# A change to a kernel

A Trainium2 kernel in raw Bass for eight cores. Each change is traced through the code before it is run; then its result is given, and at the end why.

## The inputs

From the reference program:

~~~python
kernel_name = 'mk_early_fusion_d2_tok_img768_r4_0912c6'
~~~

The reference program's inputs, by name, type and shape, before any split over the cores:

~~~text
x: float32 [32, 3, 64, 64]
txt: float32 [32, 77, 192]
L0_tok_W: float32 [192, 768]
L0_tok_b: float32 [192]
L0_attn_qkv_weight: float32 [576, 192]
L0_attn_qkv_bias: float32 [576]
L0_attn_proj_weight: float32 [192, 192]
L0_attn_proj_bias: float32 [192]
L0_ffn_gate_w: float32 [8, 192]
L0_ffn_shared_gate: float32 [2, 768, 192]
L0_ffn_shared_up: float32 [2, 768, 192]
L0_ffn_shared_down: float32 [2, 192, 768]
L0_ffn_routed_gate: float32 [8, 768, 192]
L0_ffn_routed_up: float32 [8, 768, 192]
L0_ffn_routed_down: float32 [8, 192, 768]
L1_attn_W_in: float32 [192, 1548]
L1_attn_conv_w: float32 [4, 1548]
L1_attn_theta_raw: float32 [1, 1, 12, 64, 1]
L1_attn_w_int_raw: float32 [1, 1, 6, 2, 64, 1]
L1_attn_decay_slopes: float32 [12]
L1_attn_score_scale: float32 [12]
L1_attn_score_bias: float32 [12]
L1_attn_phase_scale: float32 [12]
L1_attn_gated_norm_weight: float32 [1536]
L1_attn_W_readout: float32 [12, 128, 384]
L1_attn_W_gate: float32 [192, 1536]
L1_attn_W_out: float32 [2304, 192]
L1_ffn_ln1_g: float32 [192]
L1_ffn_ln1_b: float32 [192]
L1_ffn_qkv_w: float32 [576, 192]
L1_ffn_proj_w: float32 [192, 192]
L1_ffn_proj_b: float32 [192]
L1_ffn_ln2_g: float32 [192]
L1_ffn_ln2_b: float32 [192]
L1_ffn_gate_w: float32 [8, 192]
L1_ffn_gate_b: float32 [8]
L1_ffn_w1: float32 [8, 768, 192]
L1_ffn_b1: float32 [8, 768]
L1_ffn_w2: float32 [8, 192, 768]
L1_ffn_b2: float32 [8, 192]
~~~

## The kernel

This version passes the check below. Parts that the changes do not touch are left out, as marked.

~~~python
from contextlib import ExitStack, contextmanager
import numpy as np
import concourse.bass as bass
from concourse import mybir
F32 = mybir.dt.float32
BF16 = mybir.dt.bfloat16
I32 = mybir.dt.int32
ALU = mybir.AluOpType
ACT = mybir.ActivationFunctionType
X = mybir.AxisListType.X
NCORES = 8
BALL, NP_, NTXT, D = 32, 16, 77, 192
B = BALL // NCORES
L = NP_ + NTXT
T = B * L
TP = 124
TPG = 3
SPG = 4
GT = TP * TPG
G = T // GT
NTILE = T // TP
# ... lines 22 to 24 left out
HID, NE = 768, 8
IC = HID // 128
assert GT == SPG * L and G * GT == T and G == 1
class Core:
    def __init__(self, nc, ctx):
# ... lines 30 to 33 left out
        self.x0 = self.sb(ctx, "x0", [128, T])
        self.x1 = self.sb(ctx, "x1", [128, T])
# ... lines 36 to 39 left out
        self.eps6 = self.sb(ctx, "eps6", [128, 1])
        self.kbd = self.sb(ctx, "kbd", [128, HEADS // 4, SPG, 4, L])
        self.vo = self.sb(ctx, "vo", [L, SPG, HEADS, HD + 1])
        self.PS = ctx.enter_context(nc.psum_tensor("PS", [128, 8, 512], F32))
    def sb(self, ctx, name, shape, dt=F32):
        return ctx.enter_context(self.nc.sbuf_tensor(name, shape, dt))
# ... lines 46 to 58 left out
TTP = BALL * NTXT // NTT
# ... lines 60 to 62 left out
    at = first
# ... lines 64 to 89 left out
        rs_ready = k.sem(ctx, "em_rs_ready")
# ... lines 91 to 187 left out
def layernorm(k, tag, src, keep=None, gain=None, loads=None, add=None):
# ... lines 189 to 199 left out
        rs_ready = k.sem(ctx, tag + "rs_ready")
# ... lines 201 to 268 left out
        for dst, src in self.loads:
            sp.dma_start(dst, src).then_inc(self.w_in, 16)
def attention(k, tag, resid, aw, smooth=False, sync_work=None, pool_work=None):
    nc = k.nc
    NC = HEADS // 4
# ... lines 274 to 276 left out
    VA = HD + 1
    RING = 4
    with k.phase() as ctx:
        w0, w1, p0, p1 = aw.w0, aw.w1, aw.p0, aw.p1
        kbd, vo = k.kbd, k.vo
        qT = k.sb(ctx, tag + "qT", [128, NC, GT])
        P = k.sb(ctx, tag + "P", [L, RING, 4, L])
        PT = k.sb(ctx, tag + "PT", [L, RING, 4, L])
# ... lines 285 to 295 left out
        SB, KB, TB, TO, OB = (0, 1, 2), (3, 4, 5), (4, 5), 3, (6, 7)
        def after(e, sem, count):
            if count > 0:
                e.wait_ge(s[sem], count)
# ... lines 300 to 309 left out
        with nc.Block() as block:
# ... lines 311 to 440 left out
            def _(pe):
# ... lines 442 to 460 left out
                def turn(n):
# ... lines 462 to 466 left out
                    for j in range(4):
                        ins = pe.transpose(k.PS[0:L, TB[n % 2], j * L:(j + 1) * L], P[:, n % RING, j, :], k.ident[0:L, 0:L])
                    ins.then_inc(s["p_turned"], 1)
                def weigh(n):
# ... lines 471 to 474 left out
                    for j in range(4):
                        hd = 4 * c + j
                        ins = pe.matmul(result_of(u)[:, hd * VA:(hd + 1) * VA], PT[:, n % RING, j, :], vo[:, u, hd, :],
# ... lines 478 to 515 left out
class ExpertBuffers:
    def __init__(self, k, ctx, tag, up, down, n_up, gate, gate_b=None):
# ... lines 518 to 529 left out
        self.gate, self.gate_b = gate, gate_b
# ... lines 531 to 543 left out
        for dst, src in ((self.f0[:, h, :], self.up[e, 0:128, :]),
                         (self.f1[0:D1, h, :], self.up[e, 128:D, :]),
                         (self.f1[D1:2 * D1, h, :], self.up[e, 128:D, :]),
                         (self.fd[:, h, :].rearrange("p (c n) -> p c n", n=D),
                          self.down[e].rearrange("(c p) n -> p c n", p=128))):
            sp.dma_start(dst, src).then_inc(self.w_in[h], 16)
    def high(self, full, h, cols):
        return full[:, h, cols].bitcast(BF16)[:, 1::2]
    def low(self, po, e):
# ... lines 553 to 558 left out
def nc_sem(k, name):
    return k.nc.alloc_semaphore(name)
class Router:
# ... lines 562 to 591 left out
    def logits(self, pe):
        k, eb = self.k, self.eb
        pe.wait_ge(eb.gate_in, 16 * eb.n_gate)
        for t in range(NTILE):
# ... lines 596 to 598 left out
            ins = pe.matmul(y, k.x1[0:D1, c], eb.g1[:, :], start=False, stop=True)
# ... lines 600 to 624 left out
    def after(self, v, ins):
        self.done += 1
        ins.then_inc(self.step, 1)
        v.wait_ge(self.step, self.done)
    def shift(self, v):
        k, eb, lg = self.k, self.eb, self.lg
        for e in range(NE):
            ins = v.memset(self.rank[:, :, e], float(NE - e))
# ... lines 633 to 676 left out
def experts(k, tag, cw, n_exp, eb, gated, on_softmax, b1=None, b2=None, sync_more=None, pool_more=None):
# ... lines 678 to 680 left out
    NB = 3
# ... lines 682 to 690 left out
    with k.phase() as ctx:
# ... lines 692 to 705 left out
        def after(e, sem, count):
            if count > 0:
                e.wait_ge(sem, count)
        with nc.Block() as block:
# ... lines 710 to 726 left out
            def _(pe):
                def first(e, c):
# ... lines 729 to 739 left out
                    for q in range(NQ):
# ... lines 741 to 747 left out
                        ins = pe.matmul(y, rl[:, h, w], xr[:, :], start=False, stop=True)
                    ins.then_inc(up_mm, 1)
                def second(e, c):
# ... lines 751 to 757 left out
                    for j in range(TPG):
# ... lines 759 to 764 left out
                        ins = pe.matmul(y, lo[:, c % NB, t], dh, start=False, stop=(c == IC - 1 and j != 0))
# ... lines 766 to 780 left out
            def _(act):
# ... lines 782 to 785 left out
                for e in range(n_exp):
                    for c in range(IC):
# ... lines 788 to 792 left out
                        else:
                            act.activation(up_bank(n), up_bank(n), ACT.Gelu,
                                           bias=b1s[:, e * IC + c:e * IC + c + 1]).then_inc(hf_ready, 1)
# ... lines 796 to 801 left out
            def _(v):
                def add(e, j):
# ... lines 804 to 833 left out
KH, KQ, HH = 12, 6, 64
NKC = KH // 2
NQC = KQ // 2
NZ = 1 + NKC + 2 * NQC
KS = 4
EX = 3 * HH
# ... lines 840 to 843 left out
assert len(KV_AT) == NKC == 6 and len(Q_AT) == NQC and NZ == 13
def heads_of(c):
    return 4 * (c // 2) + c % 2, 4 * (c // 2) + 2 + c % 2
class MixerWeights:
    def __init__(self, k, ctx, tag, a):
        sb = lambda n, shape: k.sb(ctx, tag + n, shape)
        self.wi0 = sb("wi0", [128, NWI * 128])
# ... lines 851 to 857 stand in the diff
        self.nw = sb("nw", [128, KH])
        self.hp = sb("hp", [128, 8])
        self.tw = sb("tw", [128, L])
        self.ones = sb("ones", [128, L])
# ... lines 862 to 868 stand in the diff
                           (self.wg0[:, :], a["mm_wg"][0:128, :]), (self.wg1[:, :], a["mm_wg"][128:256, :])]
        self.loads = self.out_loads + self.in_loads + self.gate_loads
        self.w_in = nc_sem(k, tag + "w_in")
        self.small_in = nc_sem(k, tag + "small_in")
        self.readout_in = nc_sem(k, tag + "readout_in")
    def load_small(self, sp):
        for dst, src in self.small_loads:
            sp.dma_start(dst, src).then_inc(self.small_in, 16)
    def load_part(self, sp, part):
        for dst, src in (self.readout_loads, self.out_loads, self.in_loads, self.gate_loads)[part]:
# ... lines 879 to 892 stand in the diff
    s = {n: k.sem(ctx, "mm_" + n) for n in ("par_a", "par_v", "tw_a", "par_ready", "tw_ready")}
    def scalar(act):
        act.wait_ge(mw.small_in, 16 * len(mw.small_loads))
        act.activation(par[:, TH, :], par[:, TH, :], ACT.Sigmoid).then_inc(s["par_a"], 1)
        act.activation(par[:, PSA, :], par[:, PSC, :], ACT.Abs).then_inc(s["par_a"], 1)
        act.activation(par[:, STH, :], par[:, PSC, :], ACT.Sign).then_inc(s["par_a"], 1)
        act.activation(par[:, WINT, :], par[:, WINT, :], ACT.Exp).then_inc(s["par_a"], 1)
        act.activation(hp[:, 3:4], hp[:, 2:3], ACT.Abs).then_inc(s["tw_a"], 1)
        act.wait_ge(s["tw_a"], 1)
        act.activation(hp[:, 4:5], hp[:, 3:4], ACT.Exp, scale=-1.0).then_inc(s["tw_a"], 1)
        act.wait_ge(s["tw_a"], 2)
        act.activation(hp[:, 5:6], hp[:, 4:5], ACT.Ln, bias=1.0).then_inc(s["par_a"], 1)
        act.wait_ge(s["tw_ready"], 1)
        act.activation(tw[:, :], tw[:, :], ACT.Exp, scale=hp[:, 7:8]).then_inc(s["tw_a"], 1)
        act.wait_ge(s["par_ready"], 2)
# ... lines 908 to 913 stand in the diff
        v.scalar_tensor_tensor(hp[:, 6:7], hp[:, 2:3], 0.0, hp[:, 5:6], ALU.max, ALU.add).then_inc(s["par_v"], 1)
        v.wait_ge(s["par_v"], 3)
        v.reciprocal(par[:, TMP, :], par[:, TMP, :]).then_inc(s["par_v"], 1)
        v.tensor_scalar(hp[:, 7:8], hp[:, 6:7], -1.0, None, ALU.mult).then_inc(s["tw_ready"], 1)
        v.wait_ge(s["par_v"], 4)
        v.scalar_tensor_tensor(par[:, WINT, :], par[:, WINT, :], float(HH) ** -0.5, par[:, TMP, :], ALU.mult, ALU.mult).then_inc(s["par_v"], 1)
        v.scalar_tensor_tensor(par[:, NSTH, :], par[:, TH, :], -1.0, par[:, STH, :], ALU.mult, ALU.mult).then_inc(s["par_v"], 1)
        v.tensor_scalar(par[:, CBIAS, :], par[:, TH, :], -1.0, float(np.pi / 2), ALU.mult, ALU.add).then_inc(s["par_ready"], 1)
# ... lines 922 to 924 left out
def memory_mixer(k, tag, mw):
    nc = k.nc
    NWO = 3 * NKC
    LAST = NKC - 1
    with k.phase() as ctx:
        wi0, wi1, wg0, wg1, wr, wo, cwt = mw.wi0, mw.wi1, mw.wg0, mw.wg1, mw.wr, mw.wo, mw.cwt
        par, hp, tw, ones, mean = mw.par, mw.hp, mw.tw, mw.ones, mw.mean
# ... lines 932 to 965 stand in the diff
        def loaded(e):
            e.wait_ge(mw.w_in, 16 * len(mw.loads))
        with nc.Block() as block:
            @block.sync
            def _(sp):
                sp.dma_start(sel[:, :, :, :], mw.sel_dram).then_inc(s["sel_in"], 16)
            @block.tensor
# ... lines 973 to 979 stand in the diff
                            pe.matmul(conv_out(0), wi0[:, wc], k.x0[:, t], start=(q == 0), stop=False)
                            ins = pe.matmul(conv_out(0), wi1[:, wc], k.x1[:, t], start=False, stop=(q == SPG - 1))
                        ins.then_inc(s["z_mm"], 1)
                        return
# ... lines 984 to 1030 stand in the diff
                        ins = pe.matmul(k.PS[:, RB, j * TP:(j + 1) * TP], rs[0:TP, j:j + 1].to_broadcast([TP, 128]),
# ... lines 1032 to 1037 stand in the diff
                        t = slice(j * TP, (j + 1) * TP)
# ... lines 1039 to 1059 stand in the diff
            @block.scalar
            def _(act):
# ... lines 1062 to 1077 stand in the diff
                def softplus_end():
                    act.wait_ge(s["sp_a"], 2)
# ... lines 1080 to 1169 stand in the diff
            def _(v):
                loaded(v)
# ... lines 1172 to 1178 stand in the diff
                        ins = v.scalar_tensor_tensor(zs[:, :, q:L], ps[:, :, 0:L - q], cwt[:, m, KS - 1 - q:KS - q], zs[:, :, q:L],
# ... lines 1180 to 1186 stand in the diff
                    v.scalar_tensor_tensor(st[:, :], st[:, :], 0.0, sa[:, :], ALU.max, ALU.add).then_inc(s["sp_v"], 1)
                    v.wait_ge(s["sp_v"], 1)
                    v.tensor_tensor(st[:, :], st[:, :], tw[:, :], ALU.mult).then_inc(s["sp_v"], 1)
                    v.wait_ge(s["sp_v"], 2)
                    v.tensor_scalar(pw[:, :], st[:, :], 1e-4, 5000.0, ALU.max, ALU.min).then_inc(s["sp_v"], 1)
                    v.wait_ge(s["sp_v"], 3)
                    v.tensor_tensor_scan(pd[:, :], ones[:, :], pw[:, :], 0.0, ALU.mult, ALU.add).then_inc(s["den_v"], 1)
                    v.wait_ge(s["den_v"], 1)
                    v.tensor_scalar(pd[:, :], pd[:, :], 1e-4, None, ALU.max).then_inc(s["den_v"], 1)
                    v.wait_ge(s["den_v"], 2)
                    v.reciprocal(iv[:, :], pd[:, :]).then_inc(s["den_v"], 1)
                    v.wait_ge(s["den_v"], 3)
                    v.wait_ge(s["wk_set"], 1)
# ... lines 1200 to 1245 stand in the diff
                def values(c):
                    v.wait_ge(s["th_ready"], 2 * c + 1)
# ... lines 1248 to 1271 stand in the diff
                v.wait_ge(s["rt_ready"], 1)
                v.reciprocal(rs[0:TP, :], rt[0:TP, :]).then_inc(s["rs_ready"], 1)
                scaled(0)
                for c in range(NKC):
                    if c + 1 < NKC:
                        scaled(c + 1)
                    values(c)
                v.wait_ge(s["wo_mm"], NWO)
                for j in range(TPG):
                    h = k.H[:, j * D:(j + 1) * D]
# ... lines 1282 to 1304 stand in the diff
        mw = MixerWeights(k, ctx, "mm_", a)
        with ExitStack() as part:
            eb = ExpertBuffers(k, part, "ex1_", a["ex1_up"], a["ex1_down"], 2 * HID, a["rt1_gate"])
            cw = k.sb(part, "cw1", [TP, NTILE * (NE + 2)])
            aw = AttentionWeights(k, part, "at1_", a["at1_w"], a["at1_proj"])
# ... lines 1310 to 1351 left out
def layout(x):
# ... lines 1353 to 1360 left out
    def full(w, last=None):
        rows = np.zeros((256,) + w.shape[1:], w.dtype)
        rows[0:D] = w
        if last is not None:
            rows[D] = last
        return rows
# ... lines 1367 to 1376 left out
    gate = np.concatenate([x["L0_ffn_routed_gate"], x["L0_ffn_shared_gate"]])
# ... lines 1378 to 1395 left out
    a["mm_wi"] = full(np.concatenate([each.reshape(D, SPG * 128), w[:, 1:].reshape(D, (NZ - 1) * 128)], axis=1))
    w = chunks(x["L1_attn_conv_w"])
    w[:, 0] = np.tile(w[:, 0, 0:32], (1, SPG))
    a["mm_cw"] = w.transpose(2, 1, 0)
    ph = np.repeat(x["L1_attn_phase_scale"], HH)
    a["mm_par"] = np.stack([x["L1_attn_theta_raw"].reshape(-1)[pair], x["L1_attn_w_int_raw"].reshape(-1)[pair],
                            ph[pair]]).transpose(2, 0, 1)
# ... lines 1403 to 1415 stand in the diff
    a["mm_wo"] = np.concatenate([by_chunk[:, :, :128], rest], axis=1).reshape(3 * NKC, 128, D).transpose(1, 0, 2)
    a["c_sel"] = np.zeros((128, NKC, SPG, 128), np.float32)
    for c in range(NKC):
        for i, h in enumerate(heads_of(c)):
            for q in range(SPG):
                a["c_sel"][32 * q + h, c, q, HH * i:HH * i + HH] = 1
    a["c_dist"] = np.tile((MAXLEN - 1 - np.arange(L)).astype(np.float32), (128, 1))
# ... lines 1423 to 1430 left out
    half = NTILE
# ... lines 1432 to 1440 left out
def kernel(**inputs):
# ... lines 1442 to 1445 left out
    for core in range(NCORES):
        order = np.roll(np.arange(BALL), -core * B)
# ... lines 1448 to 1455 left out
~~~

## The check

Each version is built for the chip and then run in the instruction-level simulator with its race detector on. The run must end, and the outputs must be finite and agree with the reference within bounds. A version can fail by a data race, a semaphore race, a deadlock, NaN or inf, wrong values, a read of memory that it has not written, or a refusal by the build. The simulator fills memory that was never written with NaN and refuses most reads of bytes that still belong to an earlier tile. The race detector takes semaphore waits and drains, with what follows from them, as order. Queue order serves between TensorE's matmuls and transposes, except in the row-tile case below; on another engine it does not order a compute instruction's write after an earlier compute instruction's read, whatever the distance. It also counts as data races, when nothing orders them, two engines on one PSUM bank and 32-partition quadrant, reads included; two matmuls from different row tiles of one tiling mode into one bank and quadrant; and two Pool instructions in which different Q7 cores both read or both write the same 16 partitions, the cores being counted from each operand's start partition. A wait on an engine's compute instruction covers its earlier compute instructions. Most reads of SBUF or PSUM bytes last written under another tensor's name are refused, padding included.

## Change 1, to the kernel above

~~~diff
--- before.py
+++ after.py
@@ -851,7 +851,8 @@
         self.wi1 = sb("wi1", [128, NWI * 128])
         self.wg0 = sb("wg0", [128, KH * 128])
         self.wg1 = sb("wg1", [128, KH * 128])
-        self.wr = sb("wr", [128, KH, 2 * EX])
+        self.wr = sb("wr", [128, NKC, 2, 2 * EX])
+        self.half = sb("half", [128, 2])
         self.wo = sb("wo", [128, 3 * NKC, D])
         self.cwt = sb("cwt", [128, NZ, KS])
         self.par = sb("par", [128, 8, NKC])
@@ -862,7 +863,7 @@
         self.mean = sb("mean", [128, 1])
         self.sel_dram = a["c_sel"]
         self.small_loads = [(self.par[:, 0:3, :], a["mm_par"]), (self.hp[:, 0:3], a["mm_hp"]), (self.tw[:, :], a["c_dist"])]
-        self.readout_loads = [(self.nw[:, :], a["mm_nw"]), (self.wr[:, :, :], a["mm_wr"])]
+        self.readout_loads = [(self.nw[:, :], a["mm_nw"]), (self.wr[:, :, :, :], a["mm_wr"])]
         self.out_loads = [(self.wo[:, :, :], a["mm_wo"])]
         self.in_loads = [(self.wi0[:, :], a["mm_wi"][0:128, :]), (self.wi1[:, :], a["mm_wi"][128:256, :])]
         self.gate_loads = [(self.cwt[:, :, :], a["mm_cw"]),
@@ -879,14 +880,15 @@
             sp.dma_start(dst, src).then_inc(self.readout_in if part == 0 else self.w_in, 16)
     def scale(self, po):
         po.wait_ge(self.readout_in, 16 * len(self.readout_loads))
-        for hd in range(KH):
-            val, gate = ((0, 128), (320, 384)), ((128, 320),)
-            if hd % 4 < 2:
-                val, gate = ((0, 128), (256, 320)), ((128, 256), (320, 384))
-            for a, b in val:
-                po.tensor_scalar(self.wr[:, hd, a:b], self.wr[:, hd, a:b], self.nw[:, hd:hd + 1], 0.5, ALU.mult, ALU.mult)
-            for a, b in gate:
-                po.tensor_scalar(self.wr[:, hd, a:b], self.wr[:, hd, a:b], self.nw[:, hd:hd + 1], None, ALU.mult)
+        for c in range(NKC):
+            for part in range(2):
+                w = self.wr[:, c, part, :]
+                weight = self.nw[:, 2 * c + part:2 * c + part + 1]
+                po.tensor_scalar(w[:, 0:128], w[:, 0:128], weight, 0.5, ALU.mult, ALU.mult)
+                po.tensor_scalar(w[:, 128:256], w[:, 128:256], weight, None, ALU.mult)
+                for i in range(2):
+                    at = slice(256 + 64 * i, 320 + 64 * i)
+                    po.tensor_scalar(w[:, at], w[:, at], weight, self.half[:, i:i + 1], ALU.mult, ALU.mult)
 TH, WINT, PSC, TMP, PSA, STH, CBIAS, NSTH = range(8)
 def mixer_setup(k, ctx, mw):
     par, hp, tw = mw.par, mw.hp, mw.tw
@@ -908,6 +910,9 @@
     def vector(v):
         v.memset(mw.ones[:, :], 1.0)
         v.memset(mw.mean[:, :], 1.0 / (KH * 2 * HH))
+        for i in range(2):
+            v.memset(mw.half[64 * i:64 * i + 64, i:i + 1], 0.5)
+            v.memset(mw.half[64 * i:64 * i + 64, 1 - i:2 - i], 1.0)
         v.wait_ge(s["par_a"], 5)
         v.tensor_scalar(par[:, TH, :], par[:, TH, :], 2.999, 0.001, ALU.mult, ALU.add).then_inc(s["par_v"], 1)
         v.tensor_scalar(par[:, TMP, :], par[:, WINT, :], 1e-6, None, ALU.add).then_inc(s["par_v"], 1)
@@ -932,34 +937,46 @@
         sb = lambda n, *shape: k.sb(ctx, tag + n, [128, *shape])
         sel = sb("sel", NKC, SPG, 128)
         zz = sb("zz", NKC, 2, GT)
-        zq = sb("zq", NKC, GT)
+        zq = sb("zq", NQC, 2, GT)
         r = sb("r", NKC, GT)
         dd = sb("dd", NKC, GT)
         f = sb("f", 3, 2, GT)
         yg = sb("yg", NKC, 2, GT)
-        cs, ri = sb("cs", 2, 2, GT), sb("ri", 2, 2, GT)
+        cs = sb("cs", 2, 2, GT)
+        zw = sb("zw", 2, GT)
         ma, mb = sb("ma", 2, GT), sb("mb", 2, GT)
         sq = sb("sq", 2, 2, GT)
         z0, st, sa, pw, pd, iv = (sb(n, L) for n in ("z0", "st", "sa", "pw", "pd", "iv"))
         wk = sb("wk", 2, L)
         ms, rt, rs = (sb(n, NTILE) for n in ("ms", "rt", "rs"))
         yr, gr = dd, r
-        names = ("sel_in", "z_mm", "tap_a", "tap_v", "z_taken", "z_ready", "q_ready", "az_ready", "d_ready", "sp_a", "sp_ready",
-                 "sp_v", "den_v", "wk_set", "wk_ready", "r_a", "r_ready", "e_ready", "inv_ready", "bc_mm", "trig_ready",
-                 "csw_ready", "rot_ready", "run_v", "prod_ready", "f_ready", "g_mm", "g_ready", "h_ready", "sq_ready",
-                 "ssq_mm", "ms_ready", "rt_ready", "rs_ready", "rsb_mm", "ro_mm", "kept", "gs_ready", "th_ready", "y_ready", "wo_mm")
+        gt = k.kbd[:, :, :, :, :].rearrange("p c s j l -> p (c s j l)").rearrange("p (c i n) -> p c i n", c=NKC, i=2)
+        names = ("sel_in", "z_mm", "tap_a", "tap_v", "z_taken", "z0_ready", "z_ready", "q_ready", "n_ready", "az_ready", "d_ready",
+                 "sp_a", "sp_ready", "sp_v", "den_v", "wk_set", "wk_ready", "r_a", "r_ready", "e_ready", "inv_ready", "late_v",
+                 "late_ready", "w_mm", "rt_mm", "trig_ready", "zw_ready", "aw_ready", "rot_ready", "run_v", "prod_ready", "f_ready",
+                 "g_mm", "g_ready", "h_ready", "sq_ready", "ssq_mm", "ms_ready", "rt_ready", "rs_ready", "rsb_mm", "ro_mm", "kept",
+                 "gs_ready", "th_ready", "y_ready", "wo_mm")
         s = {n: k.sem(ctx, tag + n) for n in names}
-        CB = (0, 1, 6, 7, 0, 1, 6, 7, 0, 1, 0, 1, 0)
-        CBPREV = tuple(max((j for j in range(m) if CB[j] == CB[m]), default=-1) for m in range(NZ))
-        BC, GB, RO, SS, RB, OB = (2, 6), (4, 5), (0, 1), 4, 2, (4, 5)
+        ORDER = (1, 2, 3, 4, 5, 0, 6, 7, 8, 9, 10, 11, 12)
+        PLACE = {m: i for i, m in enumerate(ORDER)}
+        CB = (0, 1, 6, 7, 0, 1, 6, 7, 0, 1, 6, 7, 6)
+        CBPREV = tuple(max((j for j in range(i) if CB[j] == CB[i]), default=-1) for i in range(NZ))
+        GB = (4, 5, 4, 5, 4, 0, 1, 5, 4, 0, 1, 5)
+        GBPREV = tuple(max((j for j in range(g) if GB[j] == GB[g]), default=-1) for g in range(2 * NKC))
+        EARLY = 4
+        WB, RT, RO, SS, RB, OB = 2, 3, (0, 4), 7, 2, (4, 5)
         out_tile = lambda j: k.PS[0:TP, OB[j // 2], (j % 2) * D:(j % 2 + 1) * D]
-        conv_out = lambda m: k.PS[:, CB[m], 0:(L if m == 0 else GT)]
+        conv_out = lambda m: k.PS[:, CB[PLACE[m]], 0:(L if m == 0 else GT)]
         def zdst(m):
-            return z0[:, :] if m == 0 else zz[:, m - 1, 0, :] if m <= NKC else zq[:, m - 1 - NKC, :]
-        def spread(c, what):
-            return k.PS[:, BC[c % 2] + what, 0:GT]
+            if m == 0:
+                return z0[:, :]
+            if m <= NKC:
+                return zz[:, m - 1, 0, :]
+            return zq[:, (m - 1 - NKC) // 2, 1 - (m - 1 - NKC) % 2, :]
         def squares_out(c, j):
             return k.PS[0:TP, SS, 400 + c * NTILE + j:401 + c * NTILE + j]
+        def read_out(n):
+            return k.PS[:, RO[n % 2]:RO[n % 2] + 2, 0:GT]
         def after(e, sem, count):
             if count > 0:
                 e.wait_ge(s[sem], count)
@@ -973,7 +990,7 @@
             def _(pe):
                 loaded(pe)
                 def conv(m):
-                    after(pe, "z_taken", CBPREV[m] + 1)
+                    after(pe, "z_taken", CBPREV[PLACE[m]] + 1)
                     if m == 0:
                         for q in range(SPG):
                             wc, t = slice(q * 128, (q + 1) * 128), slice(q * L, (q + 1) * L)
@@ -984,47 +1001,49 @@
                     wc = slice((m + SPG - 1) * 128, (m + SPG) * 128)
                     pe.matmul(conv_out(m), wi0[:, wc], k.x0[:, :], start=True, stop=False)
                     pe.matmul(conv_out(m), wi1[:, wc], k.x1[:, :], start=False, stop=True).then_inc(s["z_mm"], 1)
-                def spread_weights(c):
+                def gate(g):
+                    after(pe, "g_ready", GBPREV[g] + 1)
+                    if GB[g] in CB:
+                        pe.wait_ge(s["z_taken"], max(i for i in range(NZ) if CB[i] == GB[g]) + 1)
+                    wc = slice(g * 128, (g + 1) * 128)
+                    y = k.PS[:, GB[g], 0:GT]
+                    pe.matmul(y, wg0[:, wc], k.x0[:, :], start=True, stop=False)
+                    pe.matmul(y, wg1[:, wc], k.x1[:, :], start=False, stop=True).then_inc(s["g_mm"], 1)
+                def spread(c, what):
+                    if what == 0:
+                        if c == 0:
+                            pe.wait_ge(s["sel_in"], 16)
+                            pe.wait_ge(s["wk_ready"], 2)
+                        after(pe, "zw_ready", c)
+                    else:
+                        after(pe, "run_v", 2 * c)
+                    for q in range(SPG):
+                        ins = pe.matmul(k.PS[:, (WB, RT)[what], q * L:(q + 1) * L], sel[:, c, q, :], wk[:, what, :], start=True, stop=True)
+                    ins.then_inc(s[("w_mm", "rt_mm")[what]], 1)
+                def squares(c):
                     if c == 0:
-                        pe.wait_ge(s["sel_in"], 16)
-                        pe.wait_ge(s["wk_ready"], 2)
-                    else:
-                        after(pe, "run_v", 2 * (c - 1))
-                        after(pe, "z_taken", 9)
-                    for q in range(SPG):
-                        for what in range(2):
-                            ins = pe.matmul(spread(c, what)[:, q * L:(q + 1) * L], sel[:, c, q, :], wk[:, what, :], start=True, stop=True)
-                    ins.then_inc(s["bc_mm"], 1)
-                def gates(c):
-                    after(pe, "h_ready", c)
-                    for i, hd in enumerate(heads_of(c)):
-                        wc = slice(hd * 128, (hd + 1) * 128)
-                        y = k.PS[:, GB[i], 0:GT]
-                        pe.matmul(y, wg0[:, wc], k.x0[:, :], start=True, stop=False)
-                        pe.matmul(y, wg1[:, wc], k.x1[:, :], start=False, stop=True).then_inc(s["g_mm"], 1)
-                def squares(c):
+                        pe.wait_ge(s["z_taken"], NZ)
                     pe.wait_ge(s["sq_ready"], 2 * c + 2)
                     for j in range(NTILE):
                         for i in range(2):
                             ins = pe.matmul(squares_out(c, j), sq[:, c % 2, i, j * TP:(j + 1) * TP], mean[:, :],
                                             start=(i == 0), stop=(i == 1))
                     ins.then_inc(s["ssq_mm"], 1)
-                def readout(c, i, q):
-                    n = 6 * c + 3 * i + q
+                def readout(c, q):
+                    n = 3 * c + q
                     if n == 0:
                         pe.wait_ge(s["z_taken"], NZ)
-                    if n >= 2:
-                        pe.wait_ge(s["kept"], kept_by(n - 2))
-                    pe.matmul(k.PS[:, RO[n % 2], 0:GT], wr[:, heads_of(c)[i], q * 128:(q + 1) * 128], f[:, c % 3, i, :],
-                              start=True, stop=True).then_inc(s["ro_mm"], 1)
-                def readouts(c):
-                    pe.wait_ge(s["h_ready"], c + 1)
-                    for i in range(2):
-                        for q in range(3):
-                            readout(c, i, q)
-                        if c == LAST and i == 0:
-                            squares(LAST - 1)
-                            squares(LAST)
+                        pe.wait_ge(s["g_ready"], 2 * NKC)
+                    if q == 0:
+                        pe.wait_ge(s["h_ready"], c + 1)
+                    after(pe, "kept", n - 1)
+                    for part in range(2):
+                        for i in range(2):
+                            rows = slice(64 * i, 64 * i + 64)
+                            ins = pe.matmul(k.PS[:, RO[n % 2] + i, 0:GT], wr[rows, c, part, q * 128:(q + 1) * 128],
+                                            f[rows, c % 3, part, :], start=(part == 0), stop=(part == 1))
+                            if part == 1:
+                                ins.then_inc(s["ro_mm"], 1)
                 def spread_scale():
                     pe.wait_ge(s["rs_ready"], 1)
                     for j in range(NTILE):
@@ -1032,6 +1051,8 @@
                                         k.ident[0:TP, 0:TP], start=True, stop=True)
                     ins.then_inc(s["rsb_mm"], 1)
                 def out_product(c, q):
+                    if c == 0 and q == 0:
+                        pe.wait_ge(s["kept"], 3 * NKC)
                     pe.wait_ge(s["y_ready"], 2 * c + (1, 1, 2)[q])
                     n = 3 * c + q
                     for j in range(TPG):
@@ -1039,21 +1060,44 @@
                         y = yg[:, c, q, t] if q < 2 else gr[:, c, t]
                         ins = pe.matmul(out_tile(j), y, wo[:, n, :], start=(n == 0 and j != 1), stop=(n == NWO - 1 and j != 0))
                     ins.then_inc(s["wo_mm"], 1)
-                for m in range(1 + NKC + 2):
+                conv(1)
+                conv(2)
+                conv(3)
+                gate(0)
+                conv(4)
+                conv(5)
+                gate(1)
+                conv(0)
+                conv(6)
+                gate(2)
+                conv(7)
+                conv(8)
+                gate(3)
+                gate(4)
+                conv(9)
+                spread(0, 0)
+                spread(0, 1)
+                for m in (10, 11, 12):
                     conv(m)
-                gates(0)
-                spread_weights(0)
-                for m in range(9, NZ):
-                    conv(m)
+                for g in (5, 6, 7, 8):
+                    gate(g)
+                spread(1, 0)
+                for g in (9, 10, 11):
+                    gate(g)
+                spread(1, 1)
                 for c in range(NKC):
-                    if c + 1 < NKC:
-                        spread_weights(c + 1)
-                        pe.wait_ge(s["h_ready"], c + 1)
-                        if c >= 1:
-                            squares(c - 1)
-                        gates(c + 1)
-                    readouts(c)
-                spread_scale()
+                    readout(c, 0)
+                    if c == LAST:
+                        squares(c)
+                    readout(c, 1)
+                    if c == LAST:
+                        spread_scale()
+                    readout(c, 2)
+                    if c + 2 < NKC:
+                        spread(c + 2, 0)
+                        spread(c + 2, 1)
+                    if c < LAST:
+                        squares(c)
                 for c in range(NKC):
                     for q in range(3):
                         out_product(c, q)
@@ -1062,16 +1106,16 @@
                 act.preload_act_table(ACT.Silu)
                 loaded(act)
                 def tap(m):
-                    act.wait_ge(s["z_mm"], m + 1)
+                    act.wait_ge(s["z_mm"], PLACE[m] + 1)
                     act.activation(zdst(m), conv_out(m), ACT.Copy, scale=cwt[:, m, KS - 1:KS]).then_inc(s["tap_a"], 1)
                 def silu(m):
-                    act.wait_ge(s["z_taken"], m + 1)
-                    act.activation(zdst(m), zdst(m), ACT.Silu).then_inc(s["z_ready" if m <= NKC else "q_ready"], 1)
-                def magnitude(c):
-                    act.wait_ge(s["z_ready"], c + 2)
-                    act.activation(zz[:, c, 1, :], zz[:, c, 0, :], ACT.Abs).then_inc(s["az_ready"], 1)
+                    act.wait_ge(s["z_taken"], PLACE[m] + 1)
+                    act.activation(zdst(m), zdst(m), ACT.Silu).then_inc(s["z0_ready" if m == 0 else "z_ready" if m <= NKC else "q_ready"], 1)
+                def gate(g):
+                    act.wait_ge(s["g_mm"], g + 1)
+                    act.activation(gt[:, g // 2, g % 2, :], k.PS[:, GB[g], 0:GT], ACT.Silu).then_inc(s["g_ready"], 1)
                 def softplus_start():
-                    act.wait_ge(s["z_ready"], 1)
+                    act.wait_ge(s["z0_ready"], 1)
                     act.activation(st[:, :], z0[:, :], ACT.Identity, scale=hp[:, 0:1], bias=hp[:, 1:2]).then_inc(s["sp_a"], 1)
                     act.wait_ge(s["sp_a"], 1)
                     act.activation(sa[:, :], st[:, :], ACT.Abs).then_inc(s["sp_a"], 1)
@@ -1080,90 +1124,101 @@
                     act.activation(sa[:, :], sa[:, :], ACT.Exp, scale=-1.0).then_inc(s["sp_a"], 1)
                     act.wait_ge(s["sp_a"], 3)
                     act.activation(sa[:, :], sa[:, :], ACT.Ln, bias=1.0).then_inc(s["sp_ready"], 1)
-                def divisor(c):
-                    act.wait_ge(s["az_ready"], c + 1)
-                    act.activation(r[:, c, :], zz[:, c, 1, :], ACT.Ln, scale=par[:, PSA, c:c + 1], bias=1.0).then_inc(s["r_a"], 1)
-                def inverse(c):
+                def divide(c):
+                    act.wait_ge(s["d_ready"], c + 1)
+                    act.activation(r[:, c, :], dd[:, c, :], ACT.Ln, scale=-1.0).then_inc(s["r_a"], 1)
                     act.wait_ge(s["r_a"], c + 1)
                     act.activation(r[:, c, :], r[:, c, :], ACT.Exp, scale=-1.0).then_inc(s["r_ready"], 1)
                 def trig(c):
-                    act.wait_ge(s["inv_ready"], c + 1)
-                    after(act, "rot_ready", c - 1)
+                    if c < EARLY:
+                        act.wait_ge(s["inv_ready"], c + 1)
+                    else:
+                        act.wait_ge(s["late_ready"], c - EARLY + 1)
+                    after(act, "prod_ready", c - 1)
                     act.activation(cs[:, c % 2, 0, :], r[:, c, :], ACT.Sin, scale=par[:, TH, c:c + 1], bias=par[:, CBIAS, c:c + 1])
                     act.activation(cs[:, c % 2, 1, :], r[:, c, :], ACT.Sin, scale=par[:, NSTH, c:c + 1],
                                    bias=par[:, STH, c:c + 1]).then_inc(s["trig_ready"], 1)
-                def gate(c):
-                    for i in range(2):
-                        y = k.PS[:, GB[i], 0:GT]
-                        act.wait_ge(s["g_mm"], 2 * c + i + 1)
-                        act.activation(y, y, ACT.Silu).then_inc(s["g_ready"], 1)
+                def magnitude(c):
+                    act.wait_ge(s["zw_ready"], c + 1)
+                    act.activation(zw[:, 1, :], zw[:, 0, :], ACT.Abs).then_inc(s["aw_ready"], 1)
                 def square(c):
                     act.wait_ge(s["h_ready"], c + 1)
                     after(act, "ssq_mm", c - 1)
                     for i in range(2):
                         act.activation(sq[:, c % 2, i, :], f[:, c % 3, i, :], ACT.Square).then_inc(s["sq_ready"], 1)
-                def keep(c):
-                    for i in range(2):
-                        for q, dst in ((0, zz), (1, yg)):
-                            n = 6 * c + 3 * i + q
-                            act.wait_ge(s["ro_mm"], n + 1)
-                            act.activation(dst[:, c, i, :], k.PS[:, RO[n % 2], 0:GT], ACT.Copy).then_inc(s["kept"], 1)
-                        n = 6 * c + 3 * i + 2
-                        low, high = slice(0, 64), slice(64, 128)
-                        vals, gts, to = ((low, high, low), (high, low, high))[i]
-                        act.wait_ge(s["ro_mm"], n + 1)
-                        act.activation(yr[to, c, :], k.PS[vals, RO[n % 2], 0:GT], ACT.Copy).then_inc(s["kept"], 1)
-                        act.activation(gr[to, c, :], k.PS[gts, RO[n % 2], 0:GT], ACT.Copy).then_inc(s["kept"], 1)
+                def keep(c, q):
+                    n = 3 * c + q
+                    act.wait_ge(s["ro_mm"], 2 * n + 2)
+                    if q < 2:
+                        act.activation((zz, yg)[q][:, c, :, :], read_out(n), ACT.Copy).then_inc(s["kept"], 1)
+                        return
+                    for i, (vals, gates) in enumerate(((slice(0, 64), slice(64, 128)), (slice(64, 128), slice(0, 64)))):
+                        to = slice(64 * i, 64 * i + 64)
+                        act.activation(yr[to, c, :], k.PS[vals, RO[n % 2] + i, 0:GT], ACT.Copy)
+                        ins = act.activation(gr[to, c, :], k.PS[gates, RO[n % 2] + i, 0:GT], ACT.Copy)
+                    ins.then_inc(s["kept"], 1)
                 def tanh(c):
                     act.wait_ge(s["gs_ready"], 2 * c + 1)
                     act.activation(yg[:, c, :, :], yg[:, c, :, :], ACT.Tanh, scale=0.5).then_inc(s["th_ready"], 1)
                     act.wait_ge(s["gs_ready"], 2 * c + 2)
                     act.activation(gr[:, c, :], gr[:, c, :], ACT.Tanh, scale=0.5).then_inc(s["th_ready"], 1)
-                for m in range(1 + NKC):
-                    tap(m)
-                    if m >= 1:
-                        silu(m - 1)
-                    if m == 2:
-                        softplus_start()
-                    if m >= 3:
-                        magnitude(m - 3)
-                silu(NKC)
-                magnitude(NKC - 2)
-                magnitude(NKC - 1)
+                tap(1)
+                tap(2)
+                silu(1)
+                tap(3)
+                silu(2)
+                gate(0)
+                tap(4)
+                silu(3)
+                tap(5)
+                silu(4)
+                gate(1)
+                tap(0)
+                silu(5)
+                tap(6)
+                silu(0)
+                softplus_start()
+                gate(2)
+                silu(6)
+                tap(7)
                 act.preload_act_table_set("natural_log_exp_and_others")
                 softplus_end()
-                tap(7)
                 for c in range(NKC):
-                    divisor(c)
-                    inverse(c)
-                    if c == 1:
-                        tap(8)
+                    if 8 + c < NZ:
+                        tap(8 + c)
+                    divide(c)
                 act.preload_act_table(ACT.Silu)
+                trig(0)
+                magnitude(0)
                 silu(7)
-                trig(0)
                 silu(8)
                 trig(1)
-                gate(0)
-                tap(9)
-                tap(10)
+                for g in (3, 4, 5, 6):
+                    gate(g)
                 silu(9)
-                tap(11)
                 silu(10)
-                tap(12)
+                magnitude(1)
+                gate(7)
+                gate(8)
                 silu(11)
                 silu(12)
+                for g in (9, 10, 11):
+                    gate(g)
                 for c in range(NKC):
-                    if 1 <= c < NKC - 1:
-                        trig(c + 1)
                     square(c)
-                    if c + 1 < NKC:
-                        gate(c + 1)
-                    else:
+                    if c == LAST:
                         act.preload_act_table(ACT.Sqrt)
-                    keep(c)
-                act.wait_ge(s["ms_ready"], 1)
-                act.activation(rt[0:TP, :], ms[0:TP, :], ACT.Sqrt, bias=k.eps6[0:TP, :]).then_inc(s["rt_ready"], 1)
-                act.preload_act_table(ACT.Tanh)
+                    keep(c, 0)
+                    if c == LAST:
+                        act.wait_ge(s["ms_ready"], 1)
+                        act.activation(rt[0:TP, :], ms[0:TP, :], ACT.Sqrt, bias=k.eps6[0:TP, :]).then_inc(s["rt_ready"], 1)
+                        act.preload_act_table(ACT.Tanh)
+                    if c + 2 < NKC:
+                        trig(c + 2)
+                    keep(c, 1)
+                    keep(c, 2)
+                    if c + 2 < NKC:
+                        magnitude(c + 2)
                 for c in range(NKC):
                     tanh(c)
             @block.vector
@@ -1172,7 +1227,8 @@
                 v.memset(wk[:, 1, 0:1], 0.0).then_inc(s["wk_set"], 1)
                 def taps(m):
                     n = 1 if m == 0 else SPG
-                    v.wait_ge(s["tap_a"], m + 1)
+                    at = PLACE[m]
+                    v.wait_ge(s["tap_a"], at + 1)
                     zs = zdst(m).rearrange("p (s l) -> p s l", s=n)
                     ps = conv_out(m).rearrange("p (s l) -> p s l", s=n)
                     for q in range(1, KS):
@@ -1180,7 +1236,7 @@
                                                      ALU.mult, ALU.add)
                         if q < KS - 1:
                             ins.then_inc(s["tap_v"], 1)
-                            v.wait_ge(s["tap_v"], 2 * m + q)
+                            v.wait_ge(s["tap_v"], 2 * at + q)
                     ins.then_inc(s["z_taken"], 1)
                 def weights():
                     v.wait_ge(s["sp_ready"], 1)
@@ -1200,46 +1256,50 @@
                     v.tensor_tensor(wk[:, 0, :], pw[:, :], iv[:, :], ALU.mult).then_inc(s["wk_ready"], 1)
                     v.tensor_tensor(wk[:, 1, 1:L], pd[:, 0:L - 1], iv[:, 1:L], ALU.mult).then_inc(s["wk_ready"], 1)
                 def weighted(c):
+                    v.wait_ge(s["w_mm"], c + 1)
+                    v.wait_ge(s["z_ready"], c + 1)
+                    after(v, "rot_ready", c)
+                    v.scalar_tensor_tensor(zw[:, 0, :], zz[:, c, 0, :], par[:, WINT, c:c + 1], k.PS[:, WB, 0:GT],
+                                           ALU.mult, ALU.mult).then_inc(s["zw_ready"], 1)
+                def refine(c):
+                    at = c - EARLY
+                    v.wait_ge(s["r_ready"], c + 1)
+                    v.wait_ge(s["d_ready"], c + 1)
+                    v.tensor_tensor(dd[:, c, :], dd[:, c, :], r[:, c, :], ALU.mult).then_inc(s["late_v"], 1)
+                    v.wait_ge(s["late_v"], at + 1)
+                    v.scalar_tensor_tensor(r[:, c, :], dd[:, c, :], 2.0, r[:, c, :], ALU.add, ALU.mult).then_inc(s["late_ready"], 1)
+                def rotate(c):
                     v.wait_ge(s["trig_ready"], c + 1)
-                    v.wait_ge(s["bc_mm"], c + 1)
-                    w = spread(c, 0).unsqueeze(1).to_broadcast([128, 2, GT])
-                    v.tensor_tensor(cs[:, c % 2, :, :], cs[:, c % 2, :, :], w, ALU.mult).then_inc(s["csw_ready"], 1)
-                def rotate(c):
-                    v.wait_ge(s["csw_ready"], c + 1)
-                    v.wait_ge(s["az_ready"], c + 1)
-                    after(v, "prod_ready", c - 1)
-                    v.scalar_tensor_tensor(ri[:, c % 2, :, :], cs[:, c % 2, :, :], par[:, WINT, c:c + 1], zz[:, c, :, :],
-                                           ALU.mult, ALU.mult).then_inc(s["rot_ready"], 1)
+                    v.wait_ge(s["aw_ready"], c + 1)
+                    v.tensor_tensor(cs[:, c % 2, :, :], cs[:, c % 2, :, :], zw[:, :, :], ALU.mult).then_inc(s["rot_ready"], 1)
                 def running(c):
                     v.wait_ge(s["rot_ready"], c + 1)
+                    v.wait_ge(s["rt_mm"], c + 1)
                     for h in range(2):
-                        x = ri[:, c % 2, h, :]
-                        v.tensor_tensor_scan(x, spread(c, 1), x, 0.0, ALU.mult, ALU.add).then_inc(s["run_v"], 1)
+                        x = cs[:, c % 2, h, :]
+                        v.tensor_tensor_scan(x, k.PS[:, RT, 0:GT], x, 0.0, ALU.mult, ALU.add).then_inc(s["run_v"], 1)
                 def products(c):
-                    v.wait_ge(s["run_v"], 2 * c + 2)
                     v.wait_ge(s["q_ready"], c - c % 2 + 2)
-                    for m, q in ((ma, 0), (mb, 1)):
-                        qq = zq[:, 2 * (c // 2) + q, :].unsqueeze(1).to_broadcast([128, 2, GT])
-                        ins = v.tensor_tensor(m[:, :, :], ri[:, c % 2, :, :], qq, ALU.mult)
+                    after(v, "f_ready", 2 * c)
+                    for h, m in enumerate((ma, mb)):
+                        v.wait_ge(s["run_v"], 2 * c + h + 1)
+                        x = cs[:, c % 2, h, :].unsqueeze(1).to_broadcast([128, 2, GT])
+                        ins = v.tensor_tensor(m[:, :, :], x, zq[:, c // 2, :, :], ALU.mult)
                     ins.then_inc(s["prod_ready"], 1)
                 def match(c):
                     v.wait_ge(s["prod_ready"], c + 1)
                     after(v, "ro_mm", 6 * (c - 2))
                     after(v, "sq_ready", 2 * (c - 2))
-                    for i in range(2):
-                        w = slice(64 * i, 64 * i + 64)
-                        v.tensor_tensor(f[0:64, c % 3, i, :], ma[w, 0, :], mb[w, 1, :], ALU.add).then_inc(s["f_ready"], 1)
-                        v.tensor_tensor(f[64:128, c % 3, i, :], ma[w, 1, :], mb[w, 0, :], ALU.subtract).then_inc(s["f_ready"], 1)
+                    v.tensor_tensor(f[:, c % 3, 0, :], ma[:, 1, :], mb[:, 0, :], ALU.add).then_inc(s["f_ready"], 1)
+                    v.tensor_tensor(f[:, c % 3, 1, :], mb[:, 1, :], ma[:, 0, :], ALU.subtract).then_inc(s["f_ready"], 1)
                 def gated(c):
                     v.wait_ge(s["g_ready"], 2 * c + 2)
-                    for i in range(2):
-                        v.wait_ge(s["f_ready"], 4 * c + 2 * i + 2)
-                        ins = v.tensor_tensor(f[:, c % 3, i, :], f[:, c % 3, i, :], k.PS[:, GB[i], 0:GT], ALU.mult)
-                    ins.then_inc(s["h_ready"], 1)
+                    v.wait_ge(s["f_ready"], 2 * c + 2)
+                    v.tensor_tensor(f[:, c % 3, :, :], f[:, c % 3, :, :], gt[:, c, :, :], ALU.mult).then_inc(s["h_ready"], 1)
                 def scaled(c):
                     if c == 0:
                         v.wait_ge(s["rsb_mm"], 1)
-                        v.wait_ge(s["kept"], 8 * NKC)
+                    v.wait_ge(s["kept"], 3 * c + 3)
                     rb = k.PS[:, RB, 0:GT]
                     v.tensor_tensor(yg[:, c, :, :], yg[:, c, :, :], rb.unsqueeze(1).to_broadcast([128, 2, GT]), ALU.mult).then_inc(s["gs_ready"], 1)
                     v.tensor_tensor(gr[:, c, :], gr[:, c, :], rb, ALU.mult).then_inc(s["gs_ready"], 1)
@@ -1248,24 +1308,22 @@
                     v.scalar_tensor_tensor(yg[:, c, :, :], yg[:, c, :, :], 1.0, zz[:, c, :, :], ALU.add, ALU.mult).then_inc(s["y_ready"], 1)
                     v.wait_ge(s["th_ready"], 2 * c + 2)
                     v.scalar_tensor_tensor(gr[:, c, :], gr[:, c, :], 1.0, yr[:, c, :], ALU.add, ALU.mult).then_inc(s["y_ready"], 1)
-                for m in range(1 + NKC):
+                for m in ORDER[0:8]:
                     taps(m)
                 weights()
-                taps(7)
-                taps(8)
+                for m in ORDER[8:NZ]:
+                    taps(m)
                 weighted(0)
-                rotate(0)
-                running(0)
-                for m in range(9, NZ):
-                    taps(m)
+                refine(EARLY)
+                refine(EARLY + 1)
                 for c in range(NKC):
+                    rotate(c)
+                    running(c)
                     products(c)
+                    if c + 1 < NKC:
+                        weighted(c + 1)
                     match(c)
                     gated(c)
-                    if c + 1 < NKC:
-                        weighted(c + 1)
-                        rotate(c + 1)
-                        running(c + 1)
                 v.wait_ge(s["ssq_mm"], NKC)
                 v.tensor_reduce(ms[0:TP, :], k.PS[0:TP, SS, 400:400 + NKC * NTILE].rearrange("p (c j) -> p j c", j=NTILE),
                                 X, ALU.add).then_inc(s["ms_ready"], 1)
@@ -1282,23 +1340,27 @@
                     v.scalar_tensor_tensor(h, out_tile(j), rs[0:TP, j:j + 1], h, ALU.mult, ALU.add)
             @block.gpsimd
             def _(po):
-                def divide(c):
+                def divisor(c):
+                    d = dd[:, c, :]
+                    po.wait_ge(s["z_ready"], c + 1)
+                    po.tensor_scalar(d, zz[:, c, 0, :], 0.0, -2.0, ALU.max, ALU.mult).then_inc(s["n_ready"], 1)
+                    po.wait_ge(s["n_ready"], c + 1)
+                    po.tensor_tensor(d, zz[:, c, 0, :], d, ALU.add).then_inc(s["az_ready"], 1)
                     po.wait_ge(s["az_ready"], c + 1)
-                    po.tensor_scalar(dd[:, c, :], zz[:, c, 1, :], par[:, PSA, c:c + 1], 1.0, ALU.mult, ALU.add).then_inc(s["d_ready"], 1)
+                    po.tensor_scalar(d, d, par[:, PSA, c:c + 1], -1.0, ALU.mult, ALU.add).then_inc(s["d_ready"], 1)
                 def refine(c):
-                    po.wait_ge(s["d_ready"], c + 1)
                     po.wait_ge(s["r_ready"], c + 1)
                     po.tensor_tensor(dd[:, c, :], dd[:, c, :], r[:, c, :], ALU.mult).then_inc(s["e_ready"], 1)
                     po.wait_ge(s["e_ready"], 2 * c + 1)
-                    po.tensor_scalar(dd[:, c, :], dd[:, c, :], -1.0, 2.0, ALU.mult, ALU.add).then_inc(s["e_ready"], 1)
+                    po.tensor_scalar(dd[:, c, :], dd[:, c, :], 2.0, None, ALU.add).then_inc(s["e_ready"], 1)
                     po.wait_ge(s["e_ready"], 2 * c + 2)
                     po.tensor_tensor(r[:, c, :], dd[:, c, :], r[:, c, :], ALU.mult).then_inc(s["inv_ready"], 1)
                 for c in range(NKC):
-                    divide(c)
-                for c in range(NKC):
+                    divisor(c)
+                for c in range(EARLY):
                     refine(c)
-def kept_by(n):
-    return n // 3 * 4 + (1, 2, 4)[n % 3]
+                po.wait_ge(s["h_ready"], NKC)
+                po.memset(k.kbd[:, :, :, :, :], 0.0)
 def program(nc, a, out):
     with ExitStack() as ctx:
         k = Core(nc, ctx)
@@ -1403,13 +1465,16 @@
     each = np.zeros((32, 3), np.float32)
     each[0:KH] = np.stack([x["L1_attn_score_scale"], x["L1_attn_score_bias"], x["L1_attn_decay_slopes"]], axis=1)
     a["mm_hp"] = np.tile(each, (SPG, 1))
-    a["mm_nw"] = x["L1_attn_gated_norm_weight"].reshape(KH, 128).T
-    a["mm_wg"] = full(x["L1_attn_W_gate"])
+    by_part = np.array([[[h * 2 * HH + part * HH + f for h in heads_of(c) for f in range(HH)] for part in range(2)]
+                        for c in range(NKC)]).reshape(-1)
+    a["mm_nw"] = x["L1_attn_gated_norm_weight"].reshape(-1)[by_part].reshape(KH, 128).T
+    a["mm_wg"] = full(x["L1_attn_W_gate"][:, by_part])
     val, gt = np.arange(EX), EX + np.arange(EX)
     even = np.concatenate([val[:128], gt[:128], val[128:], gt[128:]])
     odd = np.concatenate([val[:128], gt[:128], gt[128:], val[128:]])
     order = np.stack([odd if h % 4 >= 2 else even for h in range(KH)])
-    a["mm_wr"] = np.take_along_axis(x["L1_attn_W_readout"], order[:, None, :], axis=2).transpose(1, 0, 2)
+    w = np.take_along_axis(x["L1_attn_W_readout"], order[:, None, :], axis=2).reshape(KH * 2 * HH, 2 * EX)
+    a["mm_wr"] = w[by_part].reshape(NKC, 2, 128, 2 * EX).transpose(2, 0, 1, 3)
     w = x["L1_attn_W_out"].reshape(KH, EX, D)
     by_chunk = w[[list(heads_of(c)) for c in range(NKC)]]
     rest = by_chunk[:, :, 128:].reshape(NKC, 1, 128, D)
~~~

### Trace

1. The hunks, in the diff's order.
   - `wr` becomes `[128, NKC, 2, 2*EX]`, and `half [128,2]` is new. The load pattern follows.
   - `scale` (Pool) takes `nw` and `half` as pointer scalars.
   - `mixer_setup.vector` gains four memsets of `half`.
   - Buffers: `zq` is regrouped, `ri` goes, `zw` comes, and `gt` is a view of `k.kbd`. The semaphores, `ORDER`, `CB`, `GB`, `WB`, `RT`, `RO` and `SS` are new or altered.
   - TensorE: gates go to six bank places, spreads to banks 2 and 3, and readouts use 64-row halves.
   - ScalarE, VectorE and Pool schedules are rewritten, and Pool zeroes `kbd` at the end.
   - Host layout: `by_part` reorders `nw`, `wg` and `wr`.

2. Space and shapes. `wr` stays 12*384 floats and `zq` stays 6*372. `ri` frees 5952 bytes, `zw` takes 2976 and `half` 8, so the mixer shrinks. `gt` needs 6*2*372 = 4464 floats. `kbd` has (HEADS//4)*4*4*93, which is 4464 with 12 heads. HEADS is in a left-out line.

3. Host order. `by_part` runs (c, part, head, f) over `h*128 + part*64 + f`, so row 64*i+f of column block 2c+part is head `heads_of(c)[i]`. `nw[:, 2c+part]`, gate columns `g*128` with g = 2c+part, and `wr[:, c, part, :]` agree. Head i=0 has h%4 < 2 (`even`: value columns 256:320), and i=1 has `odd` (values 320:384). `half` is 0.5 at rows 64i, column i and 1.0 elsewhere, which halves exactly those columns.

4. Does anything order the `half` memsets before `scale`? `scale` waits only for `readout_in`, a DMA count. The memsets are on VectorE and carry no increment. Inside one block this could be a race, or a read of unwritten memory if Pool came first. If `vector` runs in an earlier block, the block's end separates them. The callers of both are in left-out lines, so this stays open.

5. Convolution order. Places 0..12 hold m = 1,2,3,4,5,0,6,...,12 in banks 0,1,6,7,0,1,6,7,0,1,6,7,6. ScalarE taps run 1,2,3,4,5,0,6,7, then 8+c; VectorE runs `ORDER[0:8]`, then the rest. Both match the counts `PLACE[m]+1`. conv(5) waits `z_taken` 1, conv(0) 2, and conv(12) at place 12 waits 11 (place 10, bank 6).

6. Gates. g=2 (bank 4) waits `g_ready` 1; g=5 (bank 0) waits `z_taken` 9; g=6 (bank 1) waits 10; g=9 waits `g_ready` 6; g=11 (bank 5) waits 8. Each waits for the last reader of its bank. No convolution enters bank 0 or 1 after place 9, and conv(9) is issued before g=5.

7. Is there a start-up cycle? `spread(0,0)` waits `wk_ready` 2, from `weights()`, which needs `sp_ready`; ScalarE gives that before its tap/divide loop. conv(9) precedes the spread, and conv(10..12) follow it. tap(10) thus waits only for the weights. `divide(c)` needs `d_ready`, hence `z_ready` c+1; silu(1..6) are all issued before the loop, while m=0 now counts `z0_ready`. trig(0) needs Pool's refine(0). magnitude(0) needs weighted(0), after all taps, which ScalarE has issued. magnitude(1) needs `spread(1,0)`, issued after g=8; g=8 waits `g_ready` 5, and ScalarE's gates 3..6 precede magnitude(1). No cycle.

8. Middle trip. VectorE c=1: rotate(1), running(1), products(1), weighted(2) with `w_mm` 3. TensorE issues `spread(2,0)` after readout(0,2), whose `kept` wait is 1. That is keep(0,0), which ScalarE does before trig(2) with `prod_ready` 1. `magnitude(2)` then finds `zw_ready` 3. At c=2, trig(4) takes `late_ready` 1 and `prod_ready` 3.

9. Reuse. `weighted(c)` overwrites `zw` after `rot_ready` c; rotate follows `aw_ready`, which also covers the Abs read. `trig(c)` overwrites `cs[c%2]` after `prod_ready` c-1, that is products(c-2). `products(c)` waits `f_ready` 2c before rewriting `ma`, `mb`. `match(3)` waits `ro_mm` 6 and `sq_ready` 2 for slot 0. Bank 2 is rewritten after `zw_ready` c and bank 3 after `run_v` 2c. All close.

10. Readout row tiles. i=0 reads rows 0:64 into bank 0 or 4; i=1 reads rows 64:128 into 1 or 5. A bank therefore sees one row tile during all readouts, and each two-part group has its own `start`. The first readout waits `z_taken` 13 and `g_ready` 12, so former users of those banks are finished. Readout n waits `kept` n-1, which is keep n-2, the former user of its pair.

11. Can `ro_mm` 2n+2 be met by readout n+1's first half? The two halves are different row tiles. The Trainium skill's TensorE page says matmuls start and end in program order and that one increment on the last tile is sound, and the check says a wait on an engine's compute instruction covers its earlier compute instructions. Closed on that basis.

12. Keeping. `zz[:, c]`, `dd[:, c]` and `r[:, c]` are overwritten after `ro_mm`. Their readers (`weighted`, Pool and VectorE refinement and trig among them) all lie upstream of `h_ready`, which TensorE waited on. The last third copies rows 64:128 of PSUM to rows 0:64 with the old low/high assignments, and `kept` follows the last copy.

13. Last trip. TensorE c=5: readout n=15, squares(5), n=16 (`kept` 15), `spread_scale`, n=17 (`kept` 16). ScalarE does keep(5,0), then the square root after `ms_ready`; VectorE needs `ssq_mm` 6, and squares(4) ended trip 4. `rs_ready` follows, and keep(5,1) comes next. Output products in banks 4 and 5 wait `kept` 18. No cycle. Squares use bank 7 after `z_taken` 13; their starts clear bits of finished columns, not data.

14. Arithmetic. Pool forms z - 2max(z,0) = -|z|, then -(1+psa|z|); Ln with scale -1 and Exp give 1/D. Refinement is (2 - D r) r, the same in VectorE's `ALU.add, ALU.mult`. The weights and WINT are positive, so |zw| equals the old product. `zq` index 1 holds q0, so f part 0 = re q0 + im q1 and part 1 = im q0 - re q1, as before.

15. `kbd` as scratch. ScalarE writes all of `gt` before `gated` reads it. Pool zeroes it after `h_ready` 6, the last reader, so no gate value remains. Pool touches SBUF only, all from partition 0. VectorE takes at most one PSUM tensor per instruction.

16. Weighing. The mixer closes in order, slots, banks and values. The riskiest new access is Pool's read of `half`: no printed wait covers it by itself, and only left-out lines can show its order. Next is `gt` over `kbd`, closed by `po.wait_ge(s["h_ready"], NKC)`. With no printed failure, a pass is forecast, with a data race as the chief alternative.

Verdict before the run: it passes the check (chance of passing: 70 in 100).

### Result

The version passed the check. It also gave the right result on a Trainium2 chip.

## Why change 1 passed

A near version failed with a data race:

~~~text
RaceCondition: Serialization hazard (Pool instruction with Q7 core 4 writing SBUF partitions 64-79 then Pool instruction with Q7 core 0 writing SBUF partitions 64-79): the earlier instruction is Pool instruction #42 and engine Pool is only synchronized with Pool instructions through #35 when the current instruction issues; two Q7 cores both reading, or both writing, the same 16 SBUF partitions at the same time can corrupt data and hang the Pool engine (seen on trn2 hardware). Make the Pool engine wait for the earlier instruction's completion before it issues the current one.
Earlier instruction:
[cut]
~~~

From that version to this one:

~~~diff
--- before.py
+++ after.py
@@ -873,5 +873,4 @@
         self.small_in = nc_sem(k, tag + "small_in")
         self.readout_in = nc_sem(k, tag + "readout_in")
-        self.half_set = nc_sem(k, tag + "half_set")
     def load_small(self, sp):
         for dst, src in self.small_loads:
@@ -881,8 +880,4 @@
             sp.dma_start(dst, src).then_inc(self.readout_in if part == 0 else self.w_in, 16)
     def scale(self, po):
-        for i in range(2):
-            po.memset(self.half[64 * i:64 * i + 64, i:i + 1], 0.5).then_inc(self.half_set, 1)
-            po.memset(self.half[64 * i:64 * i + 64, 1 - i:2 - i], 1.0).then_inc(self.half_set, 1)
-        po.wait_ge(self.half_set, 4)
         po.wait_ge(self.readout_in, 16 * len(self.readout_loads))
         for c in range(NKC):
@@ -916,4 +911,7 @@
         v.memset(mw.ones[:, :], 1.0)
         v.memset(mw.mean[:, :], 1.0 / (KH * 2 * HH))
+        for i in range(2):
+            v.memset(mw.half[64 * i:64 * i + 64, i:i + 1], 0.5)
+            v.memset(mw.half[64 * i:64 * i + 64, 1 - i:2 - i], 1.0)
         v.wait_ge(s["par_a"], 5)
         v.tensor_scalar(par[:, TH, :], par[:, TH, :], 2.999, 0.001, ALU.mult, ALU.add).then_inc(s["par_v"], 1)
@@ -1082,7 +1080,9 @@
                 for m in (10, 11, 12):
                     conv(m)
-                for g in range(5, 2 * NKC):
+                for g in (5, 6, 7, 8):
                     gate(g)
                 spread(1, 0)
+                for g in (9, 10, 11):
+                    gate(g)
                 spread(1, 1)
                 for c in range(NKC):
~~~

The place that the message reports is the filling of the new `half` tensor, which needs different constants on partitions 0–63 and 64–127. The near version did it on Pool inside `scale`: `po.memset(self.half[64 * i:64 * i + 64, i:i + 1], 0.5)` followed by the memset of the other column. For i=0 those start at partition 0, for i=1 at 64. Counting cores from the start partition, partitions 64–79 belong to core 4 of an instruction that starts at 0 and to core 0 of one that starts at 64. The message names exactly that: core 4 writing 64-79, then core 0 writing 64-79. Core 4 on 64-79 means that the earlier instruction starts at partition 0 and reaches past partition 63. The i=0 memsets stop at partition 63, so it is a Pool instruction issued before the memsets of `scale`; the message cuts its name.

The passing version issues these partial-height memsets on VectorE, `v.memset(mw.half[64 * i:64 * i + 64, i:i + 1], 0.5)`, and every Pool operand printed in the changed code starts at partition 0, so core k always meets the same partitions. The rule is stated by the check and the message.

The move dropped `po.wait_ge(self.half_set, 4)`. What orders VectorE's memsets before Pool's read of `self.half[:, i:i + 1]` is in left-out lines.

The other hunk mends a separate fault, which the message does not report and the code shows. In the near version `spread(1, 0)` followed g=11, which waits `g_ready` 8. ScalarE's gate(7), which gives that count, stands behind magnitude(1), which needs `spread(1, 0)` through `weighted(1)`. That is a cycle; the passing version issues `spread(1, 0)` after g=8.

The trace in hindsight. Step 15 came nearest, with "Pool touches SBUF only, all from partition 0", but it did not tie that to the two-core hazard that the near version met. Step 16 ranked the missing wait on `half` first; the near version failed on another hazard of the same memsets. Step 1 is wrong that the gates go to six bank places: `GB` names four banks, 0, 1, 4 and 5. Step 15 says too much with "ScalarE writes all of `gt` before `gated` reads it": `gated(c)` waits `g_ready` 2c+2, which covers only the chunks up to its own, and that is enough. Neither slip changes the verdict. The clean run settles the doubt of step 4 for the simulator: the `half` memsets are ordered before `scale`, though the ordering lines are left out. It also settles step 2, which rested on the unprinted HEADS: the `gt` view was built. Step 11 leaned on in-order matmul completion and on the check's rule for waits, and the run raised nothing against it.

To carry over. When a change fills different partition halves of a small constant tensor, check which engine does it: Pool instructions with different start partitions can put different Q7 cores on the same 16 partitions, and where both read or both write them they need a completion wait or a drain between them. When such writes move to another engine, look for what orders them before the readers.
